# A change to a kernel

A Trainium2 kernel in Tile for eight cores. Each change is traced through the code before it is run; then its result is given, and at the end why.

## The inputs

From the reference program:

~~~python
kernel_name = 'mk_adj_resnorm_d2_adj_r2_402dfb'
_drawn_inputs = setup_float32
def setup_float32(seed: int=0):
    np.random.seed(seed)
    _w = jnp.asarray
    def _rec_inputs():
        import jax
        import jax.numpy as jnp
        _gk = jax.random.key(0)
        x = -0.0005207 + 1.001 * jax.random.normal(jax.random.fold_in(_gk, 1), (8192, 128), jnp.float32)
        _a = jax.random.bernoulli(jax.random.fold_in(_gk, 2), 0.000976562, (8192, 8192))
        _a = jnp.logical_or(_a, jnp.swapaxes(_a, -1, -2))
        _a = jnp.logical_or(_a, jnp.eye(8192, dtype=bool))
        _af = _a.astype(jnp.float32)
        _af = _af * jax.random.uniform(jax.random.fold_in(_gk, 3), (8192, 8192), jnp.float32, 0.05, 1)
        adj = _af
        return (x, adj)
    x, adj = _rec_inputs()
    def _L0_gnn_setup():
        import jax, jax.numpy as jnp
        import numpy as np
        N = 8192
        F_IN = 128
        F_OUT = 128
        key = jax.random.key(0)
        k1, k2, k3, k4 = jax.random.split(key, 4)
        x = jax.random.normal(k1, (N, F_IN), dtype=jnp.float32)
        adj = jax.random.uniform(k2, (N, N), dtype=jnp.float32)
        bound = 1.0 / np.sqrt(2 * F_IN)
        W = jax.random.uniform(k3, (F_OUT, 2 * F_IN), minval=-bound, maxval=bound, dtype=jnp.float32)
        b = jax.random.uniform(k4, (F_OUT,), minval=-bound, maxval=bound, dtype=jnp.float32)
        return {'x': x, 'adj': adj, 'W': W, 'b': b}
    _L0_gnn_all = _L0_gnn_setup()
    _L0_gnn_in = {k: v for k, v in _L0_gnn_all.items() if k in ('W', 'b')}
    del _L0_gnn_all
    def _L1_gnn_setup():
        import jax, jax.numpy as jnp
        import numpy as np
        N = 4096
        IN_DIM = 128
        OUT_DIM = 128
        EDGE_P = 0.002
        key = jax.random.key(0)
        k1, k2, k3, k4 = jax.random.split(key, 4)
        H = jax.random.normal(k1, (N, IN_DIM), dtype=jnp.float32)
        A = (jax.random.uniform(k2, (N, N)) < EDGE_P).astype(jnp.float32)
        limit = np.sqrt(6.0 / (IN_DIM + OUT_DIM)).astype(np.float32)
        W = jax.random.uniform(k3, (OUT_DIM, IN_DIM), minval=-limit, maxval=limit, dtype=jnp.float32)
        bound = 1.0 / np.sqrt(IN_DIM)
        b = jax.random.uniform(k4, (OUT_DIM,), minval=-bound, maxval=bound, dtype=jnp.float32)
        return {'H': H, 'A': A, 'W': W, 'b': b}
    _L1_gnn_all = _L1_gnn_setup()
    _L1_gnn_in = {k: v for k, v in _L1_gnn_all.items() if k in ('W', 'b')}
    del _L1_gnn_all
    return {'x': x, 'adj': adj, 'L0_gnn_W': _L0_gnn_in['W'], 'L0_gnn_b': _L0_gnn_in['b'], 'L1_gnn_W': _L1_gnn_in['W'], 'L1_gnn_b': _L1_gnn_in['b']}
def setup_float32(seed=0):
    import zlib
    import numpy as np
    out = dict(_drawn_inputs(seed))
    spreads = {}
    factors = {}
    for name, (base, spread) in spreads.items():
        noise = np.random.default_rng([zlib.crc32(name.encode()), seed]).standard_normal(out[name].shape)
        drawn = base * np.exp(spread * noise) if base else spread * noise
        out[name] = jnp.asarray(drawn.astype(out[name].dtype))
    for name, factor in factors.items():
        out[name] = (out[name] * factor).astype(out[name].dtype)
    return out
def setup_inputs():
    return {k: jnp.asarray(v).astype(jnp.bfloat16) for k, v in setup_float32(0).items()}
~~~

## The kernel

This version passes the check below.

~~~python
import concourse.bass as bass
from concourse import mybir
from concourse.libnrt import (
    PhysicalAddress,
    get_dma_mask_from_physical,
    logical_to_physical_core_id,
)
from concourse.masks import make_identity
BF = mybir.dt.bfloat16
F32 = mybir.dt.float32
U32 = mybir.dt.uint32
ACTF = mybir.ActivationFunctionType
ALU = mybir.AluOpType
NCH = 8
GROUPS = [list(range(8))]
def input_shard_spec():
    return {"adj": (("core_a", "core_b", "hbm"), None)}
def kernel(tc, ins, outs):
    nc = tc.nc
    x, adj, out = ins["x"], ins["adj"], outs[0]
    W0, b0 = ins["L0_gnn_W"], ins["L0_gnn_b"]
    W1, b1 = ins["L1_gnn_W"], ins["L1_gnn_b"]
    out_v = out[:, :].rearrange("(p k s) f -> k p (s f)", p=128, k=8)
    from contextlib import ExitStack
    with ExitStack() as st:
        big = st.enter_context(tc.sbuf_pool(name="big", bufs=1))
        wk = st.enter_context(tc.sbuf_pool(name="wk", bufs=2))
        hp = st.enter_context(tc.sbuf_pool(name="hp", bufs=2))
        ps_l0 = st.enter_context(tc.psum_pool(name="psl0", bufs=2))
        ps_l1 = st.enter_context(tc.psum_pool(name="psl1", bufs=4))
        ps_e = st.enter_context(tc.psum_pool(name="pse", bufs=2))
        adjT = [big.tile([128, 32, 128], U32, name=f"adjT{k}") for k in range(NCH)]
        xc = big.tile([128, 64 * 130], BF, name="xc")
        land = big.tile([128, 8192], BF, name="land")
        xT = big.tile([128, 8, 128], BF, name="xT")
        x1 = big.tile([128, 8, 128], BF, name="x1")
        hwn = big.tile([128, 8, 128], BF, name="hwn")
        ident = big.tile([128, 128], BF, name="ident")
        wsT = big.tile([128, 128], BF, name="wsT")
        wnT = big.tile([128, 128], BF, name="wnT")
        w1T = big.tile([128, 128], BF, name="w1T")
        ones = big.tile([1, 128], BF, name="ones")
        brow = big.tile([1, 258], BF, name="brow")
        dinv = big.tile([128, 8], F32, name="dinv")
        epsc = big.tile([128, 1], F32, name="epsc")
        def scratch(k, lo, n):
            return adjT[k][:, :, :].rearrange("p a b -> p (a b)").bitcast(BF)[:, lo:lo + n]
        wn = scratch(3, 1024, 256)
        w1n = scratch(3, 1280, 128)
        wz = scratch(2, 0, 512)
        xs = [scratch(4, 512 * j, 512) for j in range(16)]
        xcv = xc[:, :].rearrange("p (s f) -> p s f", f=130)
        oall = xT
        ogd = nc.dram_tensor("ogd", [8192, 128], BF)
        ogd_v = ogd[:, :].rearrange("(p k s) f -> k p (s f)", p=128, k=8)
        gath = ogd[:, :].rearrange("(r p k s) f -> k r p (s f)", r=8, p=16, k=8)
        xall = x[:, :].rearrange("(p s) f -> p s f", p=128)
        xv = scratch(5, 0, 8192).rearrange("p (s f) -> p s f", f=128)
        adjf = adj[:, :].rearrange("(p k b g) c -> k g b p c", p=16, k=8, b=2, g=4)[0]
        adjv = adj[:, :].rearrange("(p k b g) c -> k b p g c", p=16, k=8, b=2, g=4)
        ring = [big.tile([128, 8192], BF, name=f"raw{j}")[:, :] for j in range(2)]
        ring += [scratch(7, 0, 8192), scratch(6, 0, 8192)]
        raws = {}
        def loadx(h):
            nc.sync.dma_start(out=xv[:, 16 * h:16 * h + 16, :], in_=xall[:, 16 * h:16 * h + 16, :])
        def load(k):
            raw = raws[k] = ring[(0, 1, 2, 3, 0, 1, 2, 0)[k]]
            raw3 = raw.rearrange("p (g c) -> p g c", g=4)
            if k == 0:
                for g in range(4):
                    for q in range(4):
                        eng = nc.gpsimd if q == 3 else nc.sync
                        eng.dma_start(out=raw[32 * q:32 * q + 32, 2048 * g:2048 * g + 2048],
                                      in_=adjf[g][:, :, 2048 * q:2048 * (q + 1)])
                return
            for h in range(2):
                for q in range(4):
                    for b in range(2):
                        nc.sync.dma_start(
                            out=raw3[32 * q + 16 * b:32 * q + 16 * b + 16, 2 * h:2 * h + 2, :],
                            in_=adjv[k, b][:, 2 * h:2 * h + 2, 2048 * q:2048 * (q + 1)])
        def tr(k, g):
            src = raws[k][:, 2048 * g:2048 * g + 2048].bitcast(U32).rearrange("p (a c) -> p c a", c=32)
            dst = adjT[k][:, :, :].rearrange(
                "p c (i b g) -> p g c b i", i=16, b=2, g=4)[:, g]
            nc.vector.transpose(out=dst, in_=src)
        def lhs(k, s):
            return adjT[k][:, s // 2, :].bitcast(BF).rearrange(
                "p (i e) -> p e i", e=2)[:, s % 2, :]
        def yT(j):
            pt = ps_l1.tile([128, 512], BF, name="yt", tag="l1")
            for i in range(4):
                nc.tensor.transpose(pt[:, 128 * i:128 * i + 128], xv[:, 4 * j + i, :], ident[:, :])
            nc.vector.tensor_copy(xs[j], pt[:, :])
        def yM(j):
            py = ps_l1.tile([128, 512], F32, name="yp", tag="l1")
            for i in range(4):
                nc.tensor.matmul(py[:, 128 * i:128 * i + 128], lhsT=xs[j][:, 128 * i:128 * i + 128],
                                 rhs=wnT[:, :], start=True, stop=True)
            dst = xcv[:, 4 * j:4 * j + 4, 0:128]
            src = py[:, :].rearrange("p (s f) -> p s f", f=128)
            nc.scalar.copy(dst, src)
        def ysteps(lo, hi):
            for j in range(lo, hi + 2):
                if j < hi:
                    yT(j)
                if lo <= j - 2 < hi:
                    yM(j - 2)
        z0 = {}
        def l0(k, lo, hi):
            if lo == 0:
                z0[k] = ps_l0.tile([128, 129], F32, name="l0acc")
                nc.tensor.matmul(z0[k][:, :], lhsT=ones[:, :], rhs=brow[:, 0:129], start=True, stop=False)
            for s in range(lo, hi):
                nc.tensor.matmul(z0[k][:, :], lhsT=lhs(k, s), rhs=xcv[:, s, 0:129],
                                 start=False, stop=False)
            if hi == 64:
                nc.tensor.matmul(z0[k][:, 0:128], lhsT=xT[:, k, :], rhs=wsT[:, :], start=False, stop=True)
        e1v = {}
        def e1a(k):
            stats = wk.tile([128, 6], F32, name="stats")
            mv = wk.tile([128, 2], F32, name="mv")
            dm = wk.tile([128, 1], F32, name="dm")
            sd = wk.tile([128, 2], F32, name="sd2")
            nc.vector.bn_stats(stats[:, :], z0[k][:, 0:128])
            nc.vector.tensor_scalar(dm[:, :], z0[k][:, 128:129], 1e-34, None, op0=ALU.max)
            nc.vector.bn_aggr(mv[:, :], stats[:, :])
            nc.scalar.activation(sd[:, 1:2], dm[:, :], ACTF.Sqrt)
            nc.scalar.activation(sd[:, 0:1], mv[:, 1:2], ACTF.Sqrt, bias=epsc[:, :])
            e1v[k] = (mv, sd)
        def e1b(k):
            mv, sd = e1v[k]
            rs = wk.tile([128, 2], F32, name="rs2")
            nc.vector.reciprocal(rs[:, :], sd[:, :])
            nc.vector.tensor_scalar(x1[:, k, :], z0[k][:, 0:128], mv[:, 0:1], rs[:, 0:1],
                                    op0=ALU.subtract, op1=ALU.mult)
            nc.vector.scalar_tensor_tensor(dinv[:, k:k + 1], z0[k][:, 128:129], 0.0, rs[:, 1:2],
                                           op0=ALU.is_gt, op1=ALU.mult)
        x1Ts = {}
        def e2(k):
            pt = ps_e.tile([128, 128], BF, name="pe_t", tag="pse")
            nc.tensor.transpose(pt[:, :], x1[:, k, :], ident[:, :])
            x1T = x1Ts[k] = wk.tile([128, 128], BF, name="x1T")
            nc.scalar.copy(x1T[:, :], pt[:, :])
        def e3(k):
            h = ps_e.tile([128, 128], F32, name="pe_h", tag="pse")
            nc.tensor.matmul(h[:, :], lhsT=ones[:, :], rhs=brow[:, 129:257], start=True, stop=False)
            nc.tensor.matmul(h[:, :], lhsT=x1Ts[k][:, :], rhs=w1T[:, :], start=False, stop=True)
            nc.scalar.activation(hwn[:, k, :], h[:, :], ACTF.Copy, scale=dinv[:, k:k + 1])
            hb = hp.tile([16, 1024], BF, name="hb", tag="hb")
            nc.gpsimd.dma_start(out=hb[:, :], in_=hwn[:, k, :])
            inc = c2.remote_dma_broadcast_einops(
                land[:, 1024 * k:1024 * (k + 1)], hb[:, :], remote_sem=c2.sems[k],
                repeat="R p f -> S (R p) f")
            c2.wait_inc(c2.sems[k], inc, acquire=[land[:, 1024 * k:1024 * (k + 1)]])
        bank = {}
        home = [0, 1, 2, 3, 0, 1, 6, 7]
        def acc(a):
            return bank[home[a]][:, 256 * (a in (4, 5)):256 * (a in (4, 5)) + 128]
        def l1(a, b, last):
            first = home[a] not in bank
            if a in (6, 7) and first:
                bank[a] = ps_l0.tile([128, 128], F32, name="l1late", tag="l0acc")
            elif first:
                bank[a] = ps_l1.tile([128, 512], F32, name="l1acc", tag="l1")
            if last:
                nc.tensor.matmul(acc(a), lhsT=ident[:, :], rhs=hwn[:, a, :],
                                 start=False, stop=False)
            for s in range(8):
                nc.tensor.matmul(acc(a), lhsT=lhs(a, 8 * b + s),
                                 rhs=land[:, 1024 * b + 128 * s:1024 * b + 128 * (s + 1)],
                                 start=(first and s == 0), stop=(last and s == 7 and a > 1))
        fv = {}
        def finA(a):
            y = wk.tile([128, 128], F32, name="t")
            stats = wk.tile([128, 6], F32, name="fstats")
            mv = wk.tile([128, 2], F32, name="fmv")
            sd = wk.tile([128, 1], F32, name="fsd")
            nc.scalar.activation(y[:, :], acc(a), ACTF.Relu, scale=dinv[:, a:a + 1])
            nc.vector.tensor_add(y[:, :], y[:, :], x1[:, a, :])
            nc.vector.bn_stats(stats[:, :], y[:, :])
            nc.vector.bn_aggr(mv[:, :], stats[:, :])
            nc.scalar.activation(sd[:, :], mv[:, 1:2], ACTF.Sqrt, bias=epsc[:, :])
            fv[a] = (y, mv, sd)
        def finB(a):
            y, mv, sd = fv[a]
            rs = wk.tile([128, 1], F32, name="frs")
            nc.vector.reciprocal(rs[:, :], sd[:, :])
            nc.vector.tensor_scalar(oall[:, a, :], y[:, :], mv[:, 0:1], rs[:, :],
                                    op0=ALU.subtract, op1=ALU.mult)
        def gather():
            for arm in tc.SwitchCoreId([mybir.EngineType.Pool, mybir.EngineType.SP], n=256):
                first = arm.logical - arm.logical % 8
                to = logical_to_physical_core_id(first, arm.node_id_4, trn_type="TRN2")
                pa = PhysicalAddress.from_phys(to)
                r = arm.logical % 8
                mask = get_dma_mask_from_physical(arm.pa.phys, to)
                total = 0
                for j in range(8):
                    src = logical_to_physical_core_id(first + j, arm.node_id_4, trn_type="TRN2")
                    total += bin(get_dma_mask_from_physical(src, to)).count("1")
                for a in range(8):
                    c3.remote_dma(gath[a][r], oall[:, a, :], remote_sem=c3.sems[a], pid=pa.pnc,
                                  routing_id=pa.rid, dma_engine_mask=mask)
                if r == 0:
                    for a in range(8):
                        c3.wait_inc(c3.sems[a], total, acquire=[gath[a][j] for j in range(8)])
                        nc.sync.dma_start(out=out_v[a], in_=ogd_v[a])
        def dummies(n, src):
            pw = ps_e.tile([128, 512], F32, name="pw", tag="pse")
            for _ in range(n):
                nc.tensor.matmul(pw[:, :], lhsT=src[:, 0:128], rhs=src, start=True, stop=True)
        ET = mybir.EngineType
        with tc.manual_schedule(engines={ET.PE, ET.DVE, ET.Activation, ET.SP}):
            nc.scalar.dma_start(out=wn, in_=W0[:, :])
            for h in range(4):
                loadx(h)
            nc.vector.memset(wz, 1.0)
            dummies(8, wz)
            nc.vector.memset(epsc[:, :], 1e-5)
            nc.vector.memset(ones[:, :], 1.0)
            nc.vector.memset(brow[:, 128:129], 1.0)
            nc.vector.memset(xcv[:, :, 128:130], 1.0)
            warm = wk.tile([128, 1], F32, name="warm")
            nc.scalar.activation(warm[:, :], epsc[:, :], ACTF.Sqrt)
            make_identity(nc, ident[:, :])
            nc.gpsimd.dma_start(out=w1n, in_=W1[:, :])
            pid = nc.gpsimd.partition_id()
            nc.gpsimd.dma_start(out=brow[:, 0:128], in_=b0.rearrange("(o f) -> o f", o=1))
            nc.gpsimd.dma_start(out=brow[:, 129:257], in_=b1.rearrange("(o f) -> o f", o=1))
            pt = ps_e.tile([128, 256], BF, name="pe_t", tag="pse")
            nc.tensor.transpose(pt[:, 0:128], wn[:, 128:256], ident[:, :])
            nc.tensor.transpose(pt[:, 128:256], wn[:, 0:128], ident[:, :])
            nc.scalar.copy(wnT[:, :], pt[:, 0:128])
            nc.vector.tensor_add(wsT[:, :], pt[:, 128:256], ident[:, :])
            load(0)
            ysteps(0, 16)
            pt = ps_e.tile([128, 128], BF, name="pe_t", tag="pse")
            nc.tensor.transpose(pt[:, :], w1n, ident[:, :])
            nc.scalar.copy(w1T[:, :], pt[:, :])
            nc.gpsimd.tensor_copy(
                xT[:, :, :].rearrange("p k (a s) -> p k s a", s=8),
                scratch(4, 0, 8192).rearrange("p (k s a) -> p k s a", k=8, s=8)[:, :, :, bass.ds(pid * 16, 16)])
            for g in range(4):
                tr(0, g)
            dummies(9, xc[:, 0:512])
            st2 = ExitStack()
            c2 = st2.enter_context(tc.collective(replica_groups=GROUPS, shared_outs=[land[:]], sems=8))
            st3 = ExitStack()
            c3 = None
            INF = 1e9
            ORD = (0, 4, 1, 5, 2, 3, 6, 7)
            MM = 0.0665
            end = [14.3, 20.7, 27.1, 34.4, 41.7, 49.0, 56.2, 63.5]
            arr = [[e - 3.2 + 1.05, e + 1.05] for e in end]
            trdone = [[17.8] * 4] + [[INF] * 4 for _ in range(7)]
            l0end = [INF] * 8
            e1a_t, e1b_t = [INF] * 8, [INF] * 8
            e2_t, e3_t, land_t = [INF] * 8, [INF] * 8, [INF] * 8
            l1end, finA_t, finB_t = [INF] * 8, [INF] * 8, [INF] * 8
            done = [set() for _ in range(8)]
            prev_user = {4: 0, 5: 1, 6: 2, 7: 4}
            state = {"k0": 0, "seg": 0, "ntr": 4}
            nload, idle = 1, 0.0
            pe_free, dve_free, t = 17.9, 17.9, 17.9
            def pick_pe():
                for k in range(8):
                    if e1b_t[k] + 0.15 <= t and e2_t[k] == INF:
                        e2(k)
                        e2_t[k] = t + 0.07
                        return 0.07
                    if e2_t[k] + 0.45 <= t and e3_t[k] == INF:
                        e3(k)
                        e3_t[k] = t + 0.14
                        land_t[k] = t + 0.14 + 0.35 + 6.3
                        return 0.14
                if state["seg"] or (state["k0"] < 8 and max(trdone[state["k0"]]) + 0.1 <= t):
                    k, sg = state["k0"], state["seg"]
                    l0(k, 16 * sg, 16 * sg + 16)
                    if sg == 3:
                        l0end[k] = t + 16 * MM
                        state["k0"], state["seg"] = k + 1, 0
                    else:
                        state["seg"] = sg + 1
                    return 16 * MM
                for a in ORD:
                    if max(trdone[a]) + 0.1 > t:
                        continue
                    if a in (4, 5) and a - 4 not in bank:
                        continue
                    if a in (6, 7) and e1b_t[a] + 0.1 > t:
                        continue
                    left = [b for b in range(8) if b not in done[a]]
                    ok = [b for b in left if land_t[b] <= t and (len(left) > 1 or e3_t[a] + 0.4 <= t)]
                    if ok:
                        last = len(left) == 1
                        l1(a, ok[0], last)
                        done[a].add(ok[0])
                        if last and a > 1:
                            l1end[a] = t + 9 * MM
                            if a in (4, 5):
                                assert len(done[a - 4]) == 8
                                l1end[a - 4] = l1end[a]
                        return (8 + last) * MM
                return 0
            def pick_dve():
                for k in range(8):
                    if e1a_t[k] + 0.45 <= t and e1b_t[k] == INF:
                        e1b(k)
                        e1b_t[k] = t + 0.65
                        return 0.75
                for k in range(8):
                    if l0end[k] + 0.1 <= t and e1a_t[k] == INF:
                        e1a(k)
                        e1a_t[k] = t + 0.45
                        return 0.45
                for a in ORD:
                    if finA_t[a] + 0.4 <= t and finB_t[a] == INF:
                        finB(a)
                        finB_t[a] = t + 0.45
                        return 0.45
                for a in ORD:
                    if l1end[a] + 0.5 <= t and finA_t[a] == INF:
                        finA(a)
                        finA_t[a] = t + 0.7
                        return 0.7
                n = state["ntr"]
                if n < 32 and arr[n // 4][n % 4 // 2] <= t:
                    tr(n // 4, n % 4)
                    trdone[n // 4][n % 4] = t + 1.135
                    state["ntr"] = n + 1
                    return 1.135
                return 0
            while any(f == INF for f in finB_t):
                while nload < 8 and t >= end[nload] - 9.5 and (
                        nload not in prev_user or trdone[prev_user[nload]][3] < INF):
                    load(nload)
                    nload += 1
                if pe_free <= t:
                    d = pick_pe()
                    if d:
                        idle = 0.0
                        pe_free = t + d
                    else:
                        idle += 0.01
                        if idle > 0.5 and state["k0"] < 8:
                            dummies(1, xc[:, 0:512])
                            idle = 0.0
                            pe_free = t + 0.27
                if dve_free <= t:
                    d = pick_dve()
                    if d:
                        dve_free = t + d
                if c3 is None and e3_t[7] < INF:
                    st2.close()
                    c3 = st3.enter_context(
                        tc.collective(replica_groups=GROUPS, shared_outs=[ogd[:, :]], sems=8))
                t += 0.01
            gather()
            st3.close()
~~~

## The check

Each version is built for the chip and then run in the instruction-level simulator with its race detector on. The run must end, and the outputs must be finite and agree with the reference within bounds. A version can fail by a data race, a semaphore race, a deadlock, NaN or inf, wrong values, a read of memory that it has not written, or a refusal by the build. The simulator fills memory that was never written with NaN and refuses most reads of bytes that still belong to an earlier tile. Tile gives a tile its slot at its first write; tiles of one tag take their slots in the order in which the code first writes them, while other ready work may be reordered; a deadlock over slots is found when the kernel is built.

## Change 1, to the kernel above

~~~diff
--- before.py
+++ after.py
@@ -20,6 +20,8 @@
     x, adj, out = ins["x"], ins["adj"], outs[0]
     W0, b0 = ins["L0_gnn_W"], ins["L0_gnn_b"]
     W1, b1 = ins["L1_gnn_W"], ins["L1_gnn_b"]
+    ORD = (0, 4, 1, 5, 2, 3, 6, 7)
+    out_own = out[0:1024, :].rearrange("(p k s) f -> k p (s f)", p=16, k=8)
     out_v = out[:, :].rearrange("(p k s) f -> k p (s f)", p=128, k=8)
     from contextlib import ExitStack
     with ExitStack() as st:
@@ -170,13 +172,15 @@
                 nc.tensor.matmul(acc(a), lhsT=lhs(a, 8 * b + s),
                                  rhs=land[:, 1024 * b + 128 * s:1024 * b + 128 * (s + 1)],
                                  start=(first and s == 0), stop=(last and s == 7 and a > 1))
-        fv = {}
+        fv, fy = {}, {}
+        def finR(a):
+            y = fy[a] = wk.tile([128, 128], F32, name="t")
+            nc.scalar.activation(y[:, :], acc(a), ACTF.Relu, scale=dinv[:, a:a + 1])
         def finA(a):
-            y = wk.tile([128, 128], F32, name="t")
+            y = fy[a]
             stats = wk.tile([128, 6], F32, name="fstats")
             mv = wk.tile([128, 2], F32, name="fmv")
             sd = wk.tile([128, 1], F32, name="fsd")
-            nc.scalar.activation(y[:, :], acc(a), ACTF.Relu, scale=dinv[:, a:a + 1])
             nc.vector.tensor_add(y[:, :], y[:, :], x1[:, a, :])
             nc.vector.bn_stats(stats[:, :], y[:, :])
             nc.vector.bn_aggr(mv[:, :], stats[:, :])
@@ -189,23 +193,28 @@
             nc.vector.tensor_scalar(oall[:, a, :], y[:, :], mv[:, 0:1], rs[:, :],
                                     op0=ALU.subtract, op1=ALU.mult)
         def gather():
-            for arm in tc.SwitchCoreId([mybir.EngineType.Pool, mybir.EngineType.SP], n=256):
+            ET = mybir.EngineType
+            for arm in tc.SwitchCoreId([ET.Pool, ET.SP], n=256):
                 first = arm.logical - arm.logical % 8
                 to = logical_to_physical_core_id(first, arm.node_id_4, trn_type="TRN2")
                 pa = PhysicalAddress.from_phys(to)
                 r = arm.logical % 8
                 mask = get_dma_mask_from_physical(arm.pa.phys, to)
+                if r:
+                    for a in ORD:
+                        c3.remote_dma(gath[a][r], oall[:, a, :], remote_sem=c3.sems[a], pid=pa.pnc,
+                                      routing_id=pa.rid, dma_engine_mask=mask)
+                    continue
                 total = 0
-                for j in range(8):
+                for j in range(1, 8):
                     src = logical_to_physical_core_id(first + j, arm.node_id_4, trn_type="TRN2")
                     total += bin(get_dma_mask_from_physical(src, to)).count("1")
-                for a in range(8):
-                    c3.remote_dma(gath[a][r], oall[:, a, :], remote_sem=c3.sems[a], pid=pa.pnc,
-                                  routing_id=pa.rid, dma_engine_mask=mask)
-                if r == 0:
-                    for a in range(8):
-                        c3.wait_inc(c3.sems[a], total, acquire=[gath[a][j] for j in range(8)])
-                        nc.sync.dma_start(out=out_v[a], in_=ogd_v[a])
+                c3.wait_entry_barrier(synchronizes=[gath[a][1] for a in range(8)])
+                for a in ORD:
+                    nc.gpsimd.dma_start(out=out_own[a], in_=oall[:, a, :])
+                for a in ORD:
+                    c3.wait_inc(c3.sems[a], total, acquire=[gath[a][j] for j in range(1, 8)])
+                    nc.sync.dma_start(out=out_v[a][16:128], in_=ogd_v[a][16:128])
         def dummies(n, src):
             pw = ps_e.tile([128, 512], F32, name="pw", tag="pse")
             for _ in range(n):
@@ -249,7 +258,6 @@
             st3 = ExitStack()
             c3 = None
             INF = 1e9
-            ORD = (0, 4, 1, 5, 2, 3, 6, 7)
             MM = 0.0665
             end = [14.3, 20.7, 27.1, 34.4, 41.7, 49.0, 56.2, 63.5]
             arr = [[e - 3.2 + 1.05, e + 1.05] for e in end]
@@ -257,12 +265,12 @@
             l0end = [INF] * 8
             e1a_t, e1b_t = [INF] * 8, [INF] * 8
             e2_t, e3_t, land_t = [INF] * 8, [INF] * 8, [INF] * 8
-            l1end, finA_t, finB_t = [INF] * 8, [INF] * 8, [INF] * 8
+            l1end, finR_t, finA_t, finB_t = [INF] * 8, [INF] * 8, [INF] * 8, [INF] * 8
             done = [set() for _ in range(8)]
             prev_user = {4: 0, 5: 1, 6: 2, 7: 4}
             state = {"k0": 0, "seg": 0, "ntr": 4}
             nload, idle = 1, 0.0
-            pe_free, dve_free, t = 17.9, 17.9, 17.9
+            pe_free, dve_free, act_free, t = 17.9, 17.9, 17.9, 17.9
             def pick_pe():
                 for k in range(8):
                     if e1b_t[k] + 0.15 <= t and e2_t[k] == INF:
@@ -272,7 +280,7 @@
                     if e2_t[k] + 0.45 <= t and e3_t[k] == INF:
                         e3(k)
                         e3_t[k] = t + 0.14
-                        land_t[k] = t + 0.14 + 0.35 + 6.3
+                        land_t[k] = t + 0.14 + 0.35 + (6.3 if t < 62 else 4.2)
                         return 0.14
                 if state["seg"] or (state["k0"] < 8 and max(trdone[state["k0"]]) + 0.1 <= t):
                     k, sg = state["k0"], state["seg"]
@@ -320,7 +328,7 @@
                         finB_t[a] = t + 0.45
                         return 0.45
                 for a in ORD:
-                    if l1end[a] + 0.5 <= t and finA_t[a] == INF:
+                    if finR_t[a] + 0.45 <= t and finA_t[a] == INF:
                         finA(a)
                         finA_t[a] = t + 0.7
                         return 0.7
@@ -347,6 +355,13 @@
                             dummies(1, xc[:, 0:512])
                             idle = 0.0
                             pe_free = t + 0.27
+                if act_free <= t:
+                    for a in ORD:
+                        if l1end[a] + 0.1 <= t and finR_t[a] == INF:
+                            finR(a)
+                            finR_t[a] = t
+                            act_free = t + 0.3
+                            break
                 if dve_free <= t:
                     d = pick_dve()
                     if d:
~~~

### Trace

1. Hunks in order.
   - `ORD` moves to the top, and `out_own` is added as a view of `out[0:1024]` with p=16, k=8.
   - `finR` now writes `y`, pool `wk`, tag `t`, 2 slots, by a Relu on ScalarE. `finA` takes `fy[a]` and keeps the vector work and the Sqrt.
   - `gather` is split. Ranks 1 to 7 send in `ORD`. Rank 0 counts j = 1..7, waits the entry barrier, stores its own rows from Pool, then waits `c3.sems[a]` and stores partitions 16:128.
   - The scheduling model gains `finR_t` and `act_free`, and `land_t` adds 4.2 instead of 6.3 once t ≥ 62.
   - `finA` now triggers at `finR_t[a] + 0.45`; a new block issues `finR` at most every 0.3.

2. `out_own` index check. Row p·64 + k·8 + s for p in 0..15 covers 0..1023. `out_v[a][0:16]` has the same formula, so `out_own[a]` and `out_v[a][16:128]` split `out` without overlap. The source `oall[:, a, :]` is [128,128], 16384 elements, and so is `out_own[a]` ([16,1024]). Row p·64 + a·8 + s in flat order puts partition q = 8p + s of `oall`, the layout already used by `gath[a][r]`. Values agree.

3. Gather counts. Rank 0 sends nothing to itself now, and `total` runs over `range(1, 8)`, the ranks that still send. `acquire` names `gath[a][1..7]`, and the store reads `ogd_v[a][16:128]`, the same seven shares. The first share of `ogd` is never read. The internals of `wait_entry_barrier` are not printed; its argument names one landing area per a.

4. PSUM reads. `finR(a)` reads `acc(a)` on ScalarE. For a = 0 and 4, sharing a bank, `l1end[0]` is set only with `l1end[4]`, so the Relu of 0 is written after the matmuls of 4. The later reads of `acc` are gone from `finA`, so it now touches SBUF only. Nothing new collides.

5. Is the split safe for the slots of tag `t`? The tile y(a) is first written by Relu in `finR(a)` and last read by `tensor_scalar` in `finB(a)`. Between them, `finA(a)` puts a Sqrt on ScalarE, and `finB(a)` needs its result through `reciprocal(rs, sd)`. `tc.manual_schedule(engines={ET.PE, ET.DVE, ET.Activation, ET.SP})` fixes the ScalarE and VectorE orders to the code's; ScalarE's queue is strict FIFO by the Trainium skill's PSUM page. With two slots, the n-th Relu needs the `finB` of tile n−2. If that tile's Sqrt is written after the n-th Relu, a cycle results. So the printed model has to be run to find the order.

6. Model run up to the tail. `trdone` of k ends near end[k] + 3.32, so l0(k) starts near 24.1, 30.5, 37.8, 45.1, 52.4, 59.6, 66.9 for k = 1..7 and takes 64·0.0665 = 4.26. PE gaps hold l1 chunks of 8·0.0665 = 0.53. Approximate lands: 32, 38.4, 44.2, 51.3, 58.6, 66, 71 for b = 0..6. Gap contents, with `ORD` priority:
   - 35.0–37.8: a0b0, a1b0, a2b0.
   - 42.1–45.1: a0b1, a1b1, a2b1, a3b0, a0b2, a1b2.
   - 49.4–52.4: a4b0, a4b1, a4b2, a2b2, a0b3, a4b3.
   - 56.7–59.6: a1b3, a5b0, a5b1, a5b2, a0b4, a4b4.
   - 63.9–66.9: a1b4, a5b3, a5b4, a2b3, a0b5, a4b5.

7. l0(7) ends near 71.2. `e1a` at 71.3, `e1b` at 72.2, e2 near 73, e3(7) near 73.5 to 74, so `land_t[7]` is near 78.2 to 78.6 with the 4.2 term. From 71.2 the PE does a0b6, a4b6, a1b5, a1b6, a5b5, a5b6, a2b4, a2b5, a2b6: nine chunks, done by about 76.2. Backlog remains only in a = 3, 6, 7. So at `land_t[7]` tiles 0, 4, 1, 5, 2 each have exactly b = 7 left, with about 2 units to spare.

8. Tail on the PE: each last chunk takes 9·0.0665 = 0.6. Let T be the end of a = 4. Then l1end[0] = l1end[4] = T, l1end[1] = l1end[5] = T+1.2, l1end[2] = T+1.8 (a1 itself ends at T+0.6, but its `l1end` is set with a5).

9. ScalarE block: finR(0) at T+0.1, finR(4) at T+0.4, finR(1) at T+1.3, finR(5) at T+1.6, finR(2) at T+1.9.

10. VectorE block, idle at T as all transposes are done:
   - finA(0) at T+0.55, busy to T+1.25.
   - finA(4) at T+1.25, to T+1.95. finA_t[0] is T+1.25, so finB(0) is ready at T+1.65.
   - finB(0) at T+1.95, to T+2.40.
   - finB(4), ready at T+2.35, at T+2.40, to T+2.85.
   - finA(1) at T+2.85 at the earliest; finA(5) later.

11. Code order on ScalarE is therefore Relu0, Relu4, Sqrt0, Sqrt4, Relu1, Relu5, Relu2, ..., Sqrt1, .... Slots: y0 and y4 fill both. Relu1 takes the slot of y0, freed by finB(0), which needs Sqrt0, already ahead: no cycle. Relu5 takes the slot of y4 after finB(4) and Sqrt4: also fine.

12. Relu2 needs the slot of y1 or y5. Freeing either needs finB(1) or finB(5), hence Sqrt1 or Sqrt5. Both stand behind Relu2 on ScalarE, as finA(1) comes at T+2.85 and Relu2 at T+1.9. Relu2 waits for Sqrt1, and Sqrt1 waits for Relu2. The cycle is closed. Margin is about 0.95, more than one chunk's shift in the estimate. The unchanged code had Relu and Sqrt together in `finA`, paced by VectorE, where `finB` has priority.

13. Other `wk` tiles: `fstats`, `fmv`, `fsd` are still written in `finA`, so VectorE's own pacing bounds them. `land_t` at 4.2 only alters the order, as real waits come from `c2.wait_inc`.

14. Weighing. The gather rewrite shows consistent shapes and counts. The slot cycle on tag `t` depends only on the code order, which the model fixes at build time, so it precedes any run. The forecast is a deadlock over slots: the fifth Relu waits for a tile whose Sqrt is queued behind it.

Verdict before the run: it deadlocks (chance of passing: 7 in 100).

### Result

The version deadlocked.

~~~text
concourse.bass_interp.DeadlockException: Deadlock detected!
Tile t_1674 (needed by I-1675, InstActivation from kernel.py::178) is waiting for a slot of tag 't' (without tag= or offset=, a tile's tag is its name) of pool 'wk' (bufs=2); all of that tag's slots are held by t_1662, t_1664.
If the tiles on a line above must be live at the same time, raise bufs= for their tag or give some of them another tag.
Core 0, ins I-1696, InstActivation from kernel.py::187 deadlocked waiting for instruction I-1675, InstActivation from kernel.py::178 to start in instruction I-1696
Core 0, ins I-1719, InstActivation from kernel.py::187 deadlocked waiting for instruction I-1696, InstActivation from kernel.py::187 to start in instruction I-1719
Core 0, ins I-1730, InstReciprocal from kernel.py::192 deadlocked waiting for instruction I-1696, InstActivation from kernel.py::187 to complete in instruction I-1730
Core 0, ins I-1731, InstTensorScalarPtr from kernel.py::193 deadlocked waiting for instruction I-1730, InstReciprocal from kernel.py::192 to complete in instruction I-1731
Core 0, ins I-1742, InstActivation from kernel.py::178 deadlocked waiting for instruction I-1719, InstActivation from kernel.py::187 to start in instruction I-1742
Core 0, ins I-1742, InstActivation from kernel.py::178 deadlocked waiting for instruction I-1675, InstActivation from kernel.py::178 to start in instruction I-1742
Core 0, ins I-1744, InstReciprocal from kernel.py::192 deadlocked waiting for instruction I-1719, InstActivation from kernel.py::187 to complete in instruction I-1744
Core 0, ins I-1744, InstReciprocal from kernel.py::192 deadlocked waiting for instruction I-1731, InstTensorScalarPtr from kernel.py::193 to start in instruction I-1744
Core 0, ins I-1744, InstReciprocal from kernel.py::192 deadlocked waiting for instruction I-1730, InstReciprocal from kernel.py::192 to start in instruction I-1744
Core 0, ins I-1745, InstTensorScalarPtr from kernel.py:
~~~

## Trying a fix

Step 12 found it: t_1674, needed by Relu I-1675, is likely y2, with t_1662 and t_1664 y1 and y5. Sqrt I-1696 waits behind I-1675, and I-1730 and I-1731 wait for it. Each y needs storage outside the two slots; dead `xc` has room without more SBUF.

~~~diff
--- before.py
+++ after.py
@@ -175,5 +175,5 @@
         fv, fy = {}, {}
         def finR(a):
-            y = fy[a] = wk.tile([128, 128], F32, name="t")
+            y = fy[a] = xc[:, 256 * a:256 * (a + 1)].bitcast(F32)
             nc.scalar.activation(y[:, :], acc(a), ACTF.Relu, scale=dinv[:, a:a + 1])
         def finA(a):
~~~

Eight disjoint fp32 areas take 2048 of the 8320 columns of `xc`, so no Relu waits for a slot. Every `xc` matmul precedes the first Relu, since all last chunks follow `l0(7)`. The `fsd` tiles stay bounded, as `finB` follows at most two `finA` calls. The risks are the bitcast view as an engine output and a fault hidden in the changed gather, chiefly its entry barrier; both look small. Chance of passing: 85 in 100.

The patched version passed the check.

The run confirms that eight separate areas of `xc` end the slot wait and that the bitcast view is accepted; the rewritten gather passes with it, though no run tested a hunk alone, and the patched version was not run on a chip. The patch cures the fault and keeps the early Relu. It gives up 2048 columns of `xc` as storage for anything else in the tail. Storage outside the two slots was not strictly needed: holding `finR` until the `finB` of two Relus earlier has been written would also break the cycle, though that was not run.

## Why change 1 failed

A slot of tag `t` returns only after its tile's last use, in `finB(a)`, which needs the Sqrt written in `finA(a)`. Under `tc.manual_schedule`, at most `bufs` Relus, counted from that of the oldest tile still held, may therefore be written ahead of the Sqrt that leads to that tile's release. Before the change, Relu and Sqrt stood together in `finA`, paced by VectorE with `finB` given priority, and that kept the order safe.

On a chip. The build stops while the instructions are being ordered, so no program exists and nothing reaches a chip.

The trace in hindsight. The forecast was right. Step 12 decided it, resting on steps 8 to 11; the printed ids fit its tiles 1, 5 and 2. Step 6 is off: "l0(k) starts near 24.1" leaves out `e1a(0)`. `tr(1,2)` holds VectorE from 21.75 to about 22.89, then `e1a(0)` goes before `tr(1,3)`, so `trdone[1][3]` is about 24.48 and `l0(1)` starts near 24.6. `e1a(k-1)` delays `l0(2)` to `l0(7)` in the same way, and `e2` and `e3` wait for the end of a 16-matmul segment, so the lands in that step are too early: `land_t[2]` is about 47.3, not 44.2, and the chunks listed for the gaps from 42.1 on are wrong. Step 7's nine chunks and "about 2 units to spare" are false too: about thirteen chunks of tiles 0, 4, 1, 5 and 2 remain after `l0(7)`, and they end near 79.5, just before `land_t[7]` near 79.8. Those tiles still have only b = 7 left at that point, so the order in steps 8 to 12 survives. Step 3 left the unprinted `wait_entry_barrier` open; the patched version keeps the rewritten gather and passes, which settles that doubt for the simulator. The trace named no second fault.

To carry over. When a change moves a tile's first write earlier than the work that frees it, under a manual engine order, list the code order on that engine. Where the tiles of that tag are released in the order of their first writes, check that, counted from the oldest tile still held, no more than `bufs` tiles of that tag are first written there before the instruction on that engine that leads to the oldest one's release.
